# Adjacency-masked cosine attention with linear projection, residual and layer normalisation

A Trainium2 kernel in raw Bass, and a series of changes to it. Each change is traced through the code, then its result is given.

The kernel handles 4096 rows as eight blocks of 512, and each unit computes one 512 by 512 tile of cosines on TensorE from fp16 high and low parts into the four banks of `S`. ScalarE applies tanh and exp into `E`. VectorE and GpSimd multiply by the transposed adjacency in `dT`, while TensorE transposes `E` so that the mirrored tile is served through `xT`; `accD` and `accX` collect the products with `v`, and VectorE adds them into `acc`. Four far units and the four units of block 0 are unrolled, a runtime loop covers blocks 1 to 6, and the four units of block 7 are unrolled with the closing `finish`, `residual` and `variance` steps woven in. Every engine runs its own instruction stream, and only counted semaphores order them.

## The reference

~~~python
import numpy as np
import jax
import jax.numpy as jnp
def _softmax(x, axis=-1):
    return jax.nn.softmax(x, axis=axis)
def _gelu(x):
    return jax.nn.gelu(x, approximate=True)
def _silu(x):
    return jax.nn.silu(x)
def _sigmoid(x):
    return jax.nn.sigmoid(x)
def _layernorm(x, axis=-1, eps=1e-05):
    m = jnp.mean(x, axis=axis, keepdims=True)
    v = jnp.var(x, axis=axis, keepdims=True)
    return (x - m) / jnp.sqrt(v + eps)
def _scatter_add(tgt, idx, src, axis=0):
    return tgt.at[idx].add(src)
def _segment_sum(src, seg, n):
    return jax.ops.segment_sum(src, seg, n)
kernel_name = 'mk_adj_resnorm_d1_adj_r2_68ea5c'
def setup_inputs(seed: int=0):
    np.random.seed(seed)
    _w = jnp.asarray
    def _rec_inputs():
        import jax
        import jax.numpy as jnp
        _gk = jax.random.key(seed)
        x = -0.0005207 + 1.001 * jax.random.normal(jax.random.fold_in(_gk, 1), (4096, 128), jnp.float32)
        _a = jax.random.bernoulli(jax.random.fold_in(_gk, 2), 0.000976562, (4096, 4096))
        _a = jnp.logical_or(_a, jnp.eye(4096, dtype=bool))
        _af = _a.astype(jnp.float32)
        adj = _af
        return (x, adj)
    x, adj = _rec_inputs()
    def _L0_gnn_setup():
        import jax, jax.numpy as jnp
        import numpy as np
        N = 4096
        D_IN = 128
        D_OUT = 128
        key = jax.random.key(seed)
        k_x, k_a, k_w, k_bias = jax.random.split(key, 4)
        x = jax.random.normal(k_x, (N, D_IN), dtype=jnp.float32)
        A_shape = jax.random.randint(k_a, (N, N), 0, 2).astype(jnp.float32)
        A_shape = A_shape.at[jnp.arange(N), jnp.arange(N)].set(1.0)
        lim = 1.0 / np.sqrt(D_IN)
        W = jax.random.uniform(k_w, (D_OUT, D_IN), jnp.float32, -lim, lim)
        bias = jax.random.uniform(k_bias, (D_OUT,), jnp.float32, -lim, lim)
        b = jnp.ones((1,), dtype=jnp.float32)
        return {'x': x, 'A_shape': A_shape, 'W': W, 'bias': bias, 'b': b}
    _L0_gnn_all = _L0_gnn_setup()
    _L0_gnn_in = {k: v for k, v in _L0_gnn_all.items() if k in ('W', 'bias', 'b')}
    del _L0_gnn_all
    return {'x': x, 'adj': adj, 'L0_gnn_W': _L0_gnn_in['W'], 'L0_gnn_bias': _L0_gnn_in['bias'], 'L0_gnn_b': _L0_gnn_in['b']}
def reference(x, adj, L0_gnn_W, L0_gnn_bias, L0_gnn_b):
    import jax
    import jax.numpy as jnp
    def _L0_gnn_ref(x, A_shape, W, bias, b):
        import jax, jax.numpy as jnp
        import numpy as np
        N = 4096
        D_IN = 128
        D_OUT = 128
        y = jnp.linalg.norm(x, axis=-1, keepdims=True)
        A = x @ x.T / (y @ y.T)
        A = A * b
        A = jnp.tanh(A / 8.0) * 8.0
        A = jnp.exp(A) * A_shape
        A = A / jnp.sum(A, axis=-1, keepdims=True)
        x = A @ x
        return x @ W.T + bias
    x = _layernorm(x + _L0_gnn_ref(x, adj, L0_gnn_W, L0_gnn_bias, L0_gnn_b), axis=-1)
    return x
_drawn_inputs = setup_inputs
def setup_inputs(seed=0):
    import zlib
    import numpy as np
    out = dict(_drawn_inputs(seed))
    spreads = {}
    factors = {}
    for name, (base, spread) in spreads.items():
        noise = np.random.default_rng([zlib.crc32(name.encode()), seed]).standard_normal(out[name].shape)
        drawn = base * np.exp(spread * noise) if base else spread * noise
        out[name] = jnp.asarray(drawn.astype(out[name].dtype))
    for name, factor in factors.items():
        out[name] = (out[name] * factor).astype(out[name].dtype)
    return out
~~~

## The kernel

This version passes the check below.

~~~python
import concourse.bass as bass
from concourse import mybir
from contextlib import ExitStack
def adj_attention_layernorm(nc, x, adj, w, bias, b, out):
    fp32 = mybir.dt.float32
    fp16 = mybir.dt.float16
    ALU = mybir.AluOpType
    ACT = mybir.ActivationFunctionType
    AX = mybir.AxisListType
    N, D = x.shape
    P = 128
    Q = 32
    B = 512
    NB = N // B
    C = B // P
    NC = N // P
    F = D - 1
    SPLIT = 2.0 ** 12
    EPS = 1e-5
    WARM = 21
    NEAR = 3
    UNITS = 1 + NEAR
    FAR = NB // 2
    ABLK = 1 + 2 * NEAR
    RING = ABLK
    LOAD = 16 * (P // Q)
    ctx = ExitStack()
    with ctx:
        def sb(name, shape, dt=fp32):
            return ctx.enter_context(nc.sbuf_tensor(name, shape, dt))
        def pb(name, shape, dt=fp32):
            return ctx.enter_context(nc.psum_tensor(name, shape, dt))
        def sem(name):
            return ctx.enter_context(nc.semaphore(name))
        xrow = sb("xrow", [P, NC, D])
        xs = sb("xs", [P, NC, D])
        xhi = sb("xhi", [P, NC, P], fp16)
        xlo = sb("xlo", [P, NC, P], fp16)
        v = sb("v", [P, NC, D])
        acc = sb("acc", [P, N])
        raw = [sb(f"raw{s}", [P, B // Q, P]) for s in range(RING)]
        dT = [sb(f"dT{s}", [P, C, B]) for s in range(2)]
        xT = [sb(f"xT{s}", [P, C, B]) for s in range(2)]
        E = [sb(f"E{s}", [P, C, B]) for s in range(2)]
        vJ = [sb(f"vJ{s}", [P, C, D]) for s in range(2)]
        vI = sb("vI", [P, C, D])
        xsT = [sb(f"xsT{s}", [P, B]) for s in range(2)]
        ident = sb("ident", [P, P])
        restore = sb("restore", [P, D + 1])
        wrow = sb("wrow", [P, P])
        wcT = sb("wcT", [P, P])
        wsum = sb("wsum", [P, 1])
        wmean = sb("wmean", [P, 1])
        bcol = sb("bcol", [P, 1])
        scale = sb("scale", [P, 1])
        biasb = sb("biasb", [P, D])
        ssq = sb("ssq", [P, NC])
        root = sb("root", [P, NC])
        nrm = sb("nrm", [P, NC])
        quo = sb("quo", [P, NC])
        rn = sb("rn", [P, NC])
        vn = sb("vn", [P, NC])
        rs = sb("rs", [P, NC])
        var = sb("var", [P, NC])
        std = sb("std", [P, NC])
        rstd = sb("rstd", [P, NC])
        xmean = sb("xmean", [P, NC])
        epsc = sb("epsc", [P, 1])
        warm = sb("warm", [P, 3])
        y = xs
        squares = [t[:, :, :].rearrange("p c n -> p (c n)").rearrange("p (j c n) -> p j c n", c=C, n=D)
                   for t in (dT[0], dT[1])]
        junk = sb("junk", [P, C, D])
        S = pb("S", [P, C, B])
        ET = [pb(f"ET{s}", [P, B]) for s in range(2)]
        accD = pb("accD", [P, B])
        accX = pb("accX", [P, B])
        s_x = [sem(f"s_x{J}") for J in range(NB)]
        s_raw = [sem(f"s_raw{s}") for s in range(RING)]
        s_vJ = [sem(f"s_vJ{s}") for s in range(2)]
        s_out = sem("s_out")
        s_w = sem("s_w")
        s_b = sem("s_b")
        s_bias = sem("s_bias")
        s_const = sem("s_const")
        s_id = sem("s_id")
        s_sq = sem("s_sq")
        s_ssq = sem("s_ssq")
        s_root = sem("s_root")
        s_eps = sem("s_eps")
        s_warm = sem("s_warm")
        s_nrm = sem("s_nrm")
        s_xs = sem("s_xs")
        s_wT = sem("s_wT")
        s_wc = sem("s_wc")
        s_xT = sem("s_xT")
        s_hi = sem("s_hi")
        s_cpT = sem("s_cpT")
        s_loV = sem("s_loV")
        s_loP = sem("s_loP")
        s_z = sem("s_z")
        s_v = sem("s_v")
        s_S = sem("s_S")
        s_tanh = sem("s_tanh")
        s_E = sem("s_E")
        s_tr = sem("s_tr")
        s_ET = sem("s_ET")
        s_dmV = sem("s_dmV")
        s_dmP = sem("s_dmP")
        s_xm = sem("s_xm")
        s_dagg = sem("s_dagg")
        s_xagg = sem("s_xagg")
        s_addD = sem("s_addD")
        s_addX = sem("s_addX")
        s_vI = sem("s_vI")
        s_scale = sem("s_scale")
        s_xb = sem("s_xb")
        s_xmean = sem("s_xmean")
        s_xc = sem("s_xc")
        s_fT = sem("s_fT")
        s_rs = sem("s_rs")
        s_y = sem("s_y")
        s_ssy = sem("s_ssy")
        s_std = sem("s_std")
        s_rstd = sem("s_rstd")
        s_o = sem("s_o")
        s_o_end = sem("s_o_end")
        block = ctx.enter_context(nc.Block())
        def block_of(J):
            return slice(C * J, C * J + C)
        def bc(t, J, n):
            return t[:, block_of(J)].unsqueeze(2).to_broadcast([P, C, n])
        def pairs_of(t, first, last):
            return t[:, :].rearrange("p (h j c) -> p h j c", h=2, c=C)[:, :, first:last, :]
        ring_uses = [0] * RING
        far_raw = []
        for k in range(2 * FAR):
            ring_uses[(k - 1) % RING] += 1
            far_raw.append(((k - 1) % RING, LOAD * ring_uses[(k - 1) % RING], k))
        def far_unit(k):
            return dict(g=k, I=k, J=k + FAR, pair=True, pairs=k + 1, group=k, opens=True, closes=True, slot=k % 2,
                        raw=far_raw[2 * k:2 * k + 2], early=k < 2)
        def near_unit(I, u, J=None):
            first = 2 * u - 1 if u else 0
            return dict(g=FAR + UNITS * I + u, I=I, J=J if J is not None else (I + u) & (NB - 1) if u else I, pair=u > 0,
                        pairs=FAR + NEAR * I + u, group=FAR + I, opens=u == 0, closes=u == NEAR, slot=u % 2,
                        turn=UNITS // 2 * (I - 1) + u // 2 + u % 2,
                        raw=[(s, (I + ring_uses[s] + 1) * LOAD, 2 * FAR + ABLK * I + s)
                             for s in range(first, first + (2 if u else 1))],
                        new_I=u == 1, vI=I + 1, early=False)
        straight = [far_unit(k) for k in range(FAR)] + [near_unit(0, u) for u in range(UNITS)]
        last = [near_unit(NB - 1, u) for u in range(UNITS)]
        def place_of(t):
            return t["g"] if isinstance(t["g"], int) and t["g"] < FAR + UNITS else None
        def last_place_of(t):
            return t["g"] - last[0]["g"] if isinstance(t["g"], int) and t["g"] >= last[0]["g"] else None
        FINAL = [NEAR + u for u in range(UNITS)] + [0, 1, NB - 1, 2]
        EARLY = UNITS
        early_chunks = slice(C * FINAL[0], C * FINAL[EARLY - 1] + C)
        def final_of(n):
            half = 1 if n < EARLY else n % 2
            return S[:, 2 * half:2 * half + 2, 0:2 * (D + 2)].rearrange("p a (c n) -> p a c n", c=2)
        x_pairs = xrow[:, :, :].rearrange("p (h j c) d -> p h j c d", h=2, c=C)
        def projection_of(k, h):
            return S[:, 2 + h, :] if k else ET[h][:, :]
        def pair_squares(k):
            return squares[k // 2][:, 2 * (k % 2):2 * (k % 2) + 2]
        def run(engine, step):
            for k, t in enumerate(straight):
                step(t, straight[k - 1] if k >= 1 else None, straight[k - 2] if k >= 2 else None)
            J_regs = [engine.alloc_register(f"J{u}") for u in range(1, UNITS)]
            with engine.Fori(1, NB - 1) as I:
                p2, p1 = near_unit(I - 1, UNITS - 2), near_unit(I - 1, UNITS - 1)
                for u in range(UNITS):
                    J = I
                    if u:
                        engine.reg_alu(J_regs[u - 1], I, u, ALU.add)
                        engine.reg_alu(J_regs[u - 1], J_regs[u - 1], NB - 1, ALU.bitwise_and)
                        J = engine.snap(J_regs[u - 1], min_val=0, max_val=NB - 1)
                    t = near_unit(I, u, J)
                    step(t, p1, p2)
                    p2, p1 = p1, t
            line = [near_unit(NB - 2, UNITS - 2), near_unit(NB - 2, UNITS - 1)] + last
            for k in range(2, len(line)):
                step(line[k], line[k - 1], line[k - 2])
        @block.sync
        def _(sp):
            def load_x(k):
                for J in (k, k + FAR):
                    for q in range(P // Q):
                        src = x[J * B + P * q:J * B + P * q + P, :].rearrange("(c r) d -> r c d", r=Q)
                        sp.dma_start(xrow[Q * q:Q * q + Q, block_of(J), :], src).then_inc(s_x[J], 16)
            sp.dma_start(wrow[:, :], w[:, :]).then_inc(s_w, 16)
            load_x(0)
            load_x(1)
            sp.dma_start(bcol[:, :], b.rearrange("(o n) -> o n", o=1).to_broadcast([P, 1])).then_inc(s_b, 16)
            def load(place, rows, cols):
                slot, _, before = place
                if not isinstance(before, int) or before >= RING:
                    sp.wait_ge(s_tr, before - RING + 1)
                for q in range(P // Q):
                    src = adj[bass.ds(rows * B, B), bass.ds(cols * B + P * q, P)]
                    sp.dma_start(raw[slot][Q * q:Q * q + Q, :, :], src.rearrange("(i r) n -> r i n", r=Q)) \
                        .then_inc(s_raw[slot], 16)
            def step(t, p1, p2):
                load(t["raw"][0], t["I"], t["J"])
                if t["pair"]:
                    load(t["raw"][1], t["J"], t["I"])
                if place_of(t) == 0:
                    sp.dma_start(biasb[:, :], bias.rearrange("(o n) -> o n", o=1).to_broadcast([P, D])) \
                        .then_inc(s_bias, 16)
                    for k in range(2, FAR):
                        load_x(k)
            run(sp, step)
            for n, J in enumerate(FINAL):
                if n < NB - 1:
                    sp.wait_ge(s_o, n + 1)
                else:
                    sp.wait_ge(s_o_end, 1)
                for q in range(P // Q):
                    dst = out[J * B + P * q:J * B + P * q + P, :].rearrange("(c r) d -> r c d", r=Q)
                    sp.dma_start(dst, y[Q * q:Q * q + Q, block_of(J), :]).then_inc(s_out, 16)
            sp.wait_ge(s_out, LOAD * NB)
        @block.gpsimd
        def _(pool):
            nc.gpsimd.memset(ident[:, :], 0.0).then_inc(s_id, 1)
            nc.gpsimd.memset(restore[:, :], 0.0).then_inc(s_id, 1)
            pool.wait_ge(s_id, 2)
            nc.gpsimd.affine_select(out=ident[:, :], in_=ident[:, :], compare_op=ALU.not_equal, fill=1.0, base=0,
                                    pattern=[[-1, P]], channel_multiplier=1).then_inc(s_id, 1)
            nc.gpsimd.affine_select(out=restore[:, 0:F], in_=restore[:, 0:F], compare_op=ALU.not_equal, fill=1.0,
                                    base=0, pattern=[[-1, F]], channel_multiplier=1).then_inc(s_id, 1)
            nc.gpsimd.memset(restore[:, F:D], -1.0).then_inc(s_id, 1)
            pool.wait_ge(s_id, 5)
            nc.gpsimd.affine_select(out=restore[:, F:D], in_=restore[:, F:D], compare_op=ALU.not_equal, fill=0.0,
                                    base=-F, pattern=[[0, 1]], channel_multiplier=1).then_inc(s_id, 1)
            nc.gpsimd.affine_select(out=restore[:, D:D + 1], in_=restore[:, D:D + 1], compare_op=ALU.not_equal,
                                    fill=1.0, base=-F, pattern=[[0, 1]], channel_multiplier=1).then_inc(s_id, 1)
            nc.gpsimd.memset(v[:, :, F:D], 1.0).then_inc(s_const, 1)
            nc.gpsimd.memset(acc[:, :], 0.0).then_inc(s_const, 1)
            def lower_part(k):
                pool.wait_ge(s_cpT, 2 * k + 2)
                rows = block_of(k + FAR)
                nc.gpsimd.tensor_tensor(xlo[:, rows, :].rearrange("p c n -> p (c n)"), xsT[1][:, :],
                                        xhi[:, rows, :].rearrange("p c n -> p (c n)"), ALU.subtract) \
                    .then_inc(s_loP, 1)
            def scaled(k):
                pool.wait_ge(s_nrm, 5 * min(k, 2) + 5)
                for J in (k, k + FAR):
                    nc.gpsimd.tensor_tensor(xs[:, block_of(J), :], xrow[:, block_of(J), :], bc(rn, J, D), ALU.mult) \
                        .then_inc(s_xs, 1)
            scaled(1)
            def step(t, p1, p2):
                if place_of(t) is not None and 1 <= place_of(t) < FAR - 1:
                    scaled(place_of(t) + 1)
                pool.wait_ge(s_tr, t["raw"][0][2] + 1)
                pool.wait_ge(s_E, t["g"] * 2 + 2)
                for c in range(C // 2, C):
                    nc.gpsimd.tensor_tensor(dT[t["slot"]][:, c, :], E[t["slot"]][:, c, :], dT[t["slot"]][:, c, :],
                                            ALU.mult).then_inc(s_dmP, 1)
                k = place_of(t)
                if k is not None and k < FAR:
                    if k + 1 < FAR:
                        lower_part(k + 1)
                    pool.wait_ge(s_xs, 2 * k + 2)
                    if k == 0:
                        pool.wait_ge(s_bias, 16)
                    for J in (k, k + FAR):
                        part = xrow[:, block_of(J), :]
                        nc.gpsimd.tensor_tensor(part, part, biasb[:, :].unsqueeze(1).to_broadcast([P, C, D]),
                                                ALU.add).then_inc(s_xb, 1)
                elif k is not None:
                    for n, J in enumerate((k - FAR, k)):
                        pool.wait_ge(s_xmean, 2 * (k - FAR) + n + 1)
                        part = xrow[:, block_of(J), :]
                        nc.gpsimd.tensor_tensor(part, part, bc(xmean, J, D), ALU.subtract).then_inc(s_xc, 1)
            run(pool, step)
            for n, J in enumerate(FINAL[:-1]):
                pool.wait_ge(s_rstd, 1 if n < EARLY else n - EARLY + 2)
                nc.gpsimd.tensor_tensor(y[:, block_of(J), :], y[:, block_of(J), :], bc(rstd, J, D), ALU.mult) \
                    .then_inc(s_o, 1)
        @block.scalar
        def _(act):
            act.wait_ge(s_eps, 1)
            def table_of(func, n):
                nc.scalar.activation(warm[:, n:n + 1], epsc[:, :], func).then_inc(s_warm, 1)
            table_of(ACT.Sqrt, 0)
            def squared(k):
                for J in (k, k + FAR):
                    act.wait_ge(s_x[J], LOAD)
                nc.scalar.activation(pair_squares(k), x_pairs[:, :, k], ACT.Square).then_inc(s_sq, 1)
            def rooted(first, last):
                act.wait_ge(s_ssq, 2 * min(last, 2) + max(last - 2, 0))
                nc.scalar.activation(pairs_of(root, first, last), pairs_of(ssq, first, last), ACT.Sqrt) \
                    .then_inc(s_root, 1)
            def squared_and_summed(k, h):
                J = k + FAR * h
                act.wait_ge(s_x[J], LOAD)
                for c in range(C):
                    m = C * J + c
                    done = nc.scalar.activation(pair_squares(k)[:, h, c], xrow[:, m, :], ACT.Square,
                                                accum_out=ssq[:, m:m + 1])
                done.then_inc(s_ssq, 1)
            squared_and_summed(0, 0)
            squared_and_summed(0, 1)
            rooted(0, 1)
            squared_and_summed(1, 0)
            def operands(k):
                for h in range(2):
                    act.wait_ge(s_xT, 2 * k + h + 1)
                    nc.scalar.activation(xhi[:, block_of(k + FAR * h), :].rearrange("p c n -> p (c n)"),
                                         S[:, h, :], ACT.Copy).then_inc(s_hi, 1)
                    if k >= 1 and h == 0:
                        act.wait_ge(s_z, 2 * k)
                        act.wait_ge(s_loV, k + 1)
                        if k >= 2:
                            act.wait_ge(s_loP, k - 1)
                    nc.scalar.activation(xsT[h][:, :], S[:, h, :], ACT.Copy).then_inc(s_cpT, 1)
            operands(0)
            squared_and_summed(1, 1)
            rooted(1, 2)
            act.wait_ge(s_b, 16)
            nc.scalar.activation(scale[:, :], bcol[:, :], ACT.Copy, scale=1.0 / (8.0 * SPLIT * SPLIT)) \
                .then_inc(s_scale, 1)
            table_of(ACT.Tanh, 1)
            act.wait_ge(s_scale, 1)
            def copy_v(dst, blk, s_done):
                act.dma_start(dst[:, :, :], v[:, bass.ds(blk * C, C), :]).then_inc(s_done, 16)
            def step(t, p1, p2):
                k = place_of(t)
                in_loop = not isinstance(t["g"], int)
                if k == FAR + NEAR - 1:
                    act.wait_ge(s_v, NB)
                    act.wait_ge(s_const, 1)
                    copy_v(vI, 0, s_vI)
                if in_loop and p1["new_I"]:
                    act.wait_ge(s_xagg, p1["pairs"] - 1)
                    copy_v(vI, p1["I"], s_vI)
                if in_loop or k == FAR + NEAR:
                    act.wait_ge(s_dagg, p2["g"] + 1)
                    copy_v(vJ[t["slot"]], t["J"], s_vJ[t["slot"]])
                for h in range(2):
                    half = S[:, 2 * h:2 * h + 2, :]
                    act.wait_ge(s_S, t["g"] * 2 + (h + 1))
                    nc.scalar.activation(half, half, ACT.Tanh, scale=scale[:, :]).then_inc(s_tanh, 1)
                    if h == 0 and not t["early"]:
                        act.wait_ge(s_dmV, p2["g"] * 2 + 2)
                        act.wait_ge(s_dmP, p2["g"] * 2 + 2)
                        act.wait_ge(s_ET, p2["pairs"] * C)
                    act.wait_ge(s_tanh, t["g"] * 2 + (h + 1))
                    nc.scalar.activation(E[t["slot"]][:, 2 * h:2 * h + 2, :], half, ACT.Exp, scale=8.0) \
                        .then_inc(s_E, 1)
                if k == 0:
                    squared(2)
                if k is not None and k + 1 < FAR:
                    operands(k + 1)
                if k == 0:
                    squared(3)
                    rooted(2, FAR)
                    table_of(ACT.Tanh, 2)
                if k is not None and k >= FAR:
                    for n, J in enumerate((k - FAR, k)):
                        before = 2 * (k - FAR) + n
                        act.wait_ge(s_xb, before + 1)
                        if before >= 1:
                            act.wait_ge(s_xmean, before)
                        for m in range(C * J, C * J + C):
                            done = nc.scalar.activation(junk[:, m % C, :], xrow[:, m, :], ACT.Copy, scale=1.0 / D,
                                                        accum_out=xmean[:, m:m + 1])
                        done.then_inc(s_xmean, 1)
                if last_place_of(t) is not None:
                    variance(last_place_of(t))
            def variance(n):
                if n == 0:
                    act.wait_ge(s_xmean, NB)
                else:
                    act.wait_ge(s_ssy, n)
                act.wait_ge(s_y, n + 1)
                for m in range(C * FINAL[n], C * FINAL[n] + C):
                    done = nc.scalar.activation(junk[:, m % C, :], y[:, m, :], ACT.Square, accum_out=var[:, m:m + 1])
                done.then_inc(s_ssy, 1)
            def deviation(n, chunks):
                act.wait_ge(s_ssy, n + 1)
                nc.scalar.activation(std[:, chunks], var[:, chunks], ACT.Sqrt, scale=1.0 / D, bias=epsc[:, :]) \
                    .then_inc(s_std, 1)
            run(act, step)
            deviation(EARLY - 1, early_chunks)
            for n in range(EARLY, NB):
                variance(n)
                deviation(n, block_of(FINAL[n]))
        @block.vector
        def _(dve):
            def summed(k):
                dve.wait_ge(s_sq, k - 1)
                nc.vector.tensor_reduce(pairs_of(ssq, k, k + 1)[:, :, 0], pair_squares(k), axis=AX.X, op=ALU.add) \
                    .then_inc(s_ssq, 1)
            def norms(first, last):
                part = lambda t: pairs_of(t, first, last)
                n = 5 * first
                dve.wait_ge(s_root, first + 1)
                nc.vector.reciprocal(part(quo), part(root)).then_inc(s_nrm, 1)
                dve.wait_ge(s_nrm, n + 1)
                nc.vector.tensor_tensor(part(quo), part(quo), part(ssq), ALU.mult).then_inc(s_nrm, 1)
                dve.wait_ge(s_nrm, n + 2)
                nc.vector.tensor_tensor(part(quo), part(quo), part(root), ALU.add).then_inc(s_nrm, 1)
                dve.wait_ge(s_nrm, n + 3)
                nc.vector.tensor_scalar(part(vn), part(quo), 0.5 / SPLIT, None, ALU.mult).then_inc(s_nrm, 1)
                dve.wait_ge(s_nrm, n + 4)
                nc.vector.reciprocal(part(rn), part(vn)).then_inc(s_nrm, 1)
            def lower_part(k, h=0):
                dve.wait_ge(s_cpT, 2 * k + h + 1)
                rows = block_of(k + FAR * h)
                nc.vector.tensor_tensor(xlo[:, rows, :].rearrange("p c n -> p (c n)"), xsT[h][:, :],
                                        xhi[:, rows, :].rearrange("p c n -> p (c n)"), ALU.subtract) \
                    .then_inc(s_loV, 1)
            def projected(k):
                for h in range(2):
                    J = k + FAR * h
                    dve.wait_ge(s_z, 2 * k + h + 1)
                    nc.vector.tensor_tensor(v[:, block_of(J), 0:F],
                                            projection_of(k, h).rearrange("p (c n) -> p c n", n=D)[:, :, 0:F],
                                            bc(vn, J, F), ALU.mult).then_inc(s_v, 1)
            nc.vector.memset(epsc[:, :], EPS).then_inc(s_eps, 1)
            dve.wait_ge(s_wT, 1)
            nc.vector.tensor_reduce(wsum[:, :], accD[:, 0:P], axis=AX.X, op=ALU.add).then_inc(s_wc, 1)
            dve.wait_ge(s_wc, 1)
            nc.vector.tensor_scalar(wmean[:, :], wsum[:, :], 1.0 / D, None, ALU.mult).then_inc(s_wc, 1)
            dve.wait_ge(s_wc, 2)
            nc.vector.tensor_scalar(wcT[:, :], accD[:, 0:P], wmean[:, 0:1], None, ALU.subtract).then_inc(s_wc, 1)
            norms(0, 1)
            dve.wait_ge(s_nrm, 5)
            for J in (0, FAR):
                nc.vector.tensor_tensor(xs[:, block_of(J), :], xrow[:, block_of(J), :], bc(rn, J, D), ALU.mult) \
                    .then_inc(s_xs, 1)
            lower_part(0)
            lower_part(0, 1)
            norms(1, 2)
            projected(0)
            dve.wait_ge(s_const, 2)
            def transposes(place, dst):
                slot, arrived, _ = place
                dve.wait_ge(s_raw[slot], arrived)
                nc.vector.transpose(dst[:, :, :].rearrange("p c (k q r) -> p c q k r", q=P // Q, r=Q),
                                    raw[slot][:, :, :].rearrange("p i (c r) -> p c i r", r=Q)).then_inc(s_tr, 1)
            def add(total, rows, done):
                part = acc[:, bass.ds(rows * B, B)]
                nc.vector.tensor_tensor(part, total[:, :], part, ALU.add).then_inc(done, 1)
            def add_d(p):
                dve.wait_ge(s_dagg, p["g"] + 1)
                dve.wait_ge(s_addX, p["pairs"] - 1)
                if not isinstance(p["group"], int) or p["group"] > 0:
                    dve.wait_ge(s_addD, p["group"])
                add(accD, p["I"], s_addD)
            def add_x(p):
                dve.wait_ge(s_xagg, p["pairs"])
                if not isinstance(p["pairs"], int) or p["pairs"] > 1:
                    dve.wait_ge(s_addX, p["pairs"] - 1)
                    dve.wait_ge(s_addD, p["group"])
                add(accX, p["J"], s_addX)
            def adds(p):
                if p["closes"]:
                    add_d(p)
                if p["pair"]:
                    add_x(p)
            def residual(n):
                J = FINAL[n]
                sums = final_of(n)[:, :, :, D]
                if n == 0:
                    dve.wait_ge(s_xc, NB)
                dve.wait_ge(s_fT, n + 1)
                nc.vector.reciprocal(rs[:, block_of(J)].rearrange("p (a c) -> p a c", a=2), sums).then_inc(s_rs, 1)
                dve.wait_ge(s_rs, n + 1)
                for c in range(C):
                    m = C * J + c
                    done = nc.vector.scalar_tensor_tensor(y[:, m, :], final_of(n)[:, c // 2, c % 2, 0:D],
                                                          rs[:, m:m + 1], xrow[:, m, :], ALU.mult, ALU.add)
                done.then_inc(s_y, 1)
            def reciprocal_of_std(count, chunks):
                dve.wait_ge(s_std, count)
                nc.vector.reciprocal(rstd[:, chunks], std[:, chunks]).then_inc(s_rstd, 1)
            def step(t, p1, p2):
                s = t["slot"]
                if place_of(t) == 1:
                    norms(2, FAR)
                if place_of(t) in (0, 1):
                    dve.wait_ge(s_ssq, 2 * t["g"] + 4)
                if not t["early"]:
                    dve.wait_ge(s_dagg, p2["g"] + 1)
                transposes(t["raw"][0], dT[s])
                if p2 is not None:
                    adds(p2)
                if t["pair"]:
                    if not t["early"]:
                        dve.wait_ge(s_xagg, p2["pairs"])
                    transposes(t["raw"][1], xT[s])
                dve.wait_ge(s_E, t["g"] * 2 + 1)
                dve.wait_ge(s_tr, t["raw"][-1][2] + 1)
                for c in range(C // 2):
                    nc.vector.tensor_tensor(dT[s][:, c, :], E[s][:, c, :], dT[s][:, c, :], ALU.mult) \
                        .then_inc(s_dmV, 1)
                k = place_of(t)
                n = last_place_of(t)
                if n == 0:
                    residual(n)
                if t["pair"]:
                    for c in range(C):
                        if c == 2 and k == 0:
                            summed(2)
                        if c == 2 and k is not None and k + 1 < FAR:
                            lower_part(k + 1)
                        if c == 2 and k == 0:
                            summed(3)
                        if c == 2 and k is not None and k + 1 < FAR:
                            projected(k + 1)
                        if c == 2 and n is not None:
                            residual(n)
                        dve.wait_ge(s_ET, (t["pairs"] - 1) * C + (c + 1))
                        nc.vector.tensor_tensor(xT[s][:, c, :], ET[c % 2][:, :], xT[s][:, c, :], ALU.mult) \
                            .then_inc(s_xm, 1)
            run(dve, step)
            adds(last[-2])
            reciprocal_of_std(1, early_chunks)
            residual(EARLY)
            residual(EARLY + 1)
            reciprocal_of_std(2, block_of(FINAL[EARLY]))
            add_d(last[-1])
            residual(EARLY + 2)
            reciprocal_of_std(3, block_of(FINAL[EARLY + 1]))
            add_x(last[-1])
            reciprocal_of_std(4, block_of(FINAL[EARLY + 2]))
            residual(EARLY + 3)
            end = block_of(FINAL[-1])
            reciprocal_of_std(5, end)
            dve.wait_ge(s_rstd, 5)
            nc.vector.tensor_tensor(y[:, end, :], y[:, end, :], bc(rstd, FINAL[-1], D), ALU.mult).then_inc(s_o_end, 1)
        @block.tensor
        def _(pe):
            pe.wait_ge(s_id, 7)
            pe.wait_ge(s_w, 16)
            nc.tensor.transpose(accD[:, 0:P], wrow[:, :], ident[:, :]).then_inc(s_wT, 1)
            for n in range(WARM):
                nc.tensor.matmul(accX[:, 0:P], ident[:, :], ident[:, :], start=n == 0, stop=n == WARM - 1)
            def transpose_x(k):
                if k >= 1:
                    pe.wait_ge(s_E, 2 * k)
                for h in range(2):
                    pe.wait_ge(s_xs, 2 * k + h + 1)
                    for c in range(C):
                        done = nc.tensor.transpose(S[:, h, P * c:P * c + P], xs[:, C * (k + FAR * h) + c, :],
                                                   ident[:, :])
                    done.then_inc(s_xT, 1)
            def project(k):
                if k == 0:
                    pe.wait_ge(s_wc, 3)
                for h in range(2):
                    pe.wait_ge(s_cpT, 2 * k + h + 1)
                    for c in range(C):
                        done = nc.tensor.matmul(projection_of(k, h)[:, P * c:P * c + P], xsT[h][:, P * c:P * c + P],
                                                wcT[:, :], start=True, stop=True)
                    done.then_inc(s_z, 1)
            transpose_x(0)
            project(0)
            def by_block(part):
                return part[:, :, :].rearrange("p (j c) n -> p j (c n)", c=C)
            def cosines(t):
                k = place_of(t)
                if k is not None and k < FAR:
                    pe.wait_ge(s_cpT, 2 * k + 2)
                    pe.wait_ge(s_loV, k + 2)
                    if k >= 1:
                        pe.wait_ge(s_loP, k)
                for c in range(C):
                    if k is not None and 1 <= k < FAR and c == 2:
                        pe.wait_ge(s_v, 2 * k + 2)
                    if last_place_of(t) is not None and last_place_of(t) >= 1 and c == 2:
                        pe.wait_ge(s_y, last_place_of(t))
                    if not (isinstance(t["g"], int) and t["g"] == 0) and c % 2 == 0:
                        pe.wait_ge(s_E, t["g"] * 2 - 1 + c // 2)
                    for n, (left, right) in enumerate(((xhi, xhi), (xhi, xlo), (xlo, xhi))):
                        done = nc.tensor.matmul(S[:, c, :], by_block(left)[:, t["J"], P * c:P * c + P],
                                                by_block(right)[:, t["I"], :],
                                                start=n == 0, stop=n == 2)
                    if c % 2:
                        done.then_inc(s_S, 1)
            def reads_v(p):
                return place_of(p) is not None or last_place_of(p) is not None
            def aggregate_d(p):
                direct = reads_v(p)
                if not direct:
                    pe.wait_ge(s_vJ[p["slot"]], (p["turn"] + 1) * 16)
                if p["opens"] and not (isinstance(p["group"], int) and p["group"] == 0):
                    pe.wait_ge(s_addD, p["group"])
                for c in range(C):
                    if c == 0:
                        pe.wait_ge(s_dmV, p["g"] * 2 + 2)
                    if c == C // 2:
                        pe.wait_ge(s_dmP, p["g"] * 2 + 2)
                    v_of_J = v[:, C * p["J"] + c, :] if direct else vJ[p["slot"]][:, c, :]
                    done = nc.tensor.matmul(accD[:, :], v_of_J, dT[p["slot"]][:, c, :],
                                            start=p["opens"] and c == 0, stop=p["closes"] and c == C - 1)
                done.then_inc(s_dagg, 1)
            def aggregate_x(p, h):
                direct = reads_v(p)
                if h == 0:
                    if not direct:
                        pe.wait_ge(s_vI, p["vI"] * 16)
                    if not isinstance(p["pairs"], int) or p["pairs"] > 1:
                        pe.wait_ge(s_addX, p["pairs"] - 1)
                    pe.wait_ge(s_xm, p["pairs"] * C)
                for c in range(2 * h, 2 * h + 2):
                    v_of_I = v[:, C * p["I"] + c, :] if direct else vI[:, c, :]
                    done = nc.tensor.matmul(accX[:, :], v_of_I, xT[p["slot"]][:, c, :],
                                            start=c == 0, stop=c == C - 1)
                if h == 1:
                    done.then_inc(s_xagg, 1)
            def transpose_E(t, h):
                pe.wait_ge(s_E, t["g"] * 2 + 2)
                if place_of(t) == 0:
                    pe.wait_ge(s_v, 2)
                    pe.wait_ge(s_const, 1)
                for k in range(2 * h, 2 * h + 2):
                    if k < 2:
                        if isinstance(t["pairs"], int) and t["pairs"] == 1:
                            pass
                        else:
                            pe.wait_ge(s_xm, (t["pairs"] - 1) * C - (1 - k))
                    else:
                        pe.wait_ge(s_xm, (t["pairs"] - 1) * C + (k - 1))
                    for c in range(C):
                        done = nc.tensor.transpose(ET[k % 2][:, P * c:P * c + P],
                                                   E[t["slot"]][:, c, P * k:P * k + P], ident[:, :])
                    done.then_inc(s_ET, 1)
            def finish(n):
                J = FINAL[n]
                if n < EARLY:
                    pe.wait_ge(s_E, last[n]["g"] * 2 + 2)
                    pe.wait_ge(s_addX, FAR + NEAR * J)
                    pe.wait_ge(s_addD, FAR + J + 1)
                elif n < NB - 2:
                    pe.wait_ge(s_addX, last[n - EARLY + 1]["pairs"])
                elif n == NB - 2:
                    pe.wait_ge(s_addD, last[-1]["group"] + 1)
                else:
                    pe.wait_ge(s_addX, last[-1]["pairs"])
                if n >= EARLY + 1:
                    pe.wait_ge(s_y, max(n - 1, EARLY))
                for c in range(C):
                    m = C * J + c
                    done = nc.tensor.matmul(final_of(n)[:, c // 2, c % 2, 0:D + 1], acc[:, P * m:P * m + P],
                                            restore[:, :], start=True, stop=True)
                done.then_inc(s_fT, 1)
            def step(t, p1, p2):
                cosines(t)
                if p1 is not None:
                    aggregate_d(p1)
                k = place_of(t)
                more = k is not None and k + 1 < FAR
                n = last_place_of(t)
                for h in range(2):
                    if more and h == 1:
                        project(k + 1)
                    if n == 0 and h == 1:
                        finish(n)
                    if t["pair"]:
                        transpose_E(t, h)
                    if n is not None and n >= 1 and h == 0:
                        finish(n)
                    if more and h == 0:
                        transpose_x(k + 1)
                    if p1 is not None and p1["pair"]:
                        aggregate_x(p1, h)
            run(pe, step)
            finish(EARLY)
            aggregate_d(last[-1])
            finish(EARLY + 1)
            aggregate_x(last[-1], 0)
            finish(EARLY + 2)
            aggregate_x(last[-1], 1)
            finish(EARLY + 3)
def kernel(x, adj, L0_gnn_W, L0_gnn_bias, L0_gnn_b):
    import numpy as np
    import concourse.bacc as bacc
    from concourse.bass_utils import run_bass_kernel_spmd
    nc = bacc.Bacc("TRN2", target_bir_lowering=False, num_devices=1)
    arrays = dict(x=x, adj=adj, w=L0_gnn_W, bias=L0_gnn_bias, b=L0_gnn_b)
    arrays = {f"in_{k}": np.ascontiguousarray(a) for k, a in arrays.items()}
    ins = [nc.dram_tensor(k, a.shape, mybir.dt.from_np(a.dtype), kind="ExternalInput").ap() for k, a in arrays.items()]
    out = nc.dram_tensor("out", x.shape, mybir.dt.float32, kind="ExternalOutput").ap()
    adj_attention_layernorm(nc, *ins, out)
    return run_bass_kernel_spmd(nc, [arrays], core_ids=[0]).results[0]["out"]
~~~

## The check

Each version is built for the chip and then run in the instruction-level simulator with its race detector on. The run must end, and the outputs must be finite and agree with the reference within bounds. A version can fail by a data race (a PSUM bank conflict among them), a semaphore race, a deadlock, NaN or inf, wrong values, a read of memory that it has not written, or a refusal by the build. The simulator fills memory that was never written with NaN and refuses most reads of bytes that still belong to an earlier tile.

## Change 1, to the kernel above

~~~diff
--- before.py
+++ after.py
@@ -112,6 +112,7 @@
         s_xagg = sem("s_xagg")
         s_addD = sem("s_addD")
         s_addX = sem("s_addX")
+        s_add_end = sem("s_add_end")
         s_vI = sem("s_vI")
         s_scale = sem("s_scale")
         s_xb = sem("s_xb")
@@ -125,6 +126,7 @@
         s_rstd = sem("s_rstd")
         s_o = sem("s_o")
         s_o_end = sem("s_o_end")
+        s_out_pool = sem("s_out_pool")
         block = ctx.enter_context(nc.Block())
         def block_of(J):
             return slice(C * J, C * J + C)
@@ -183,6 +185,10 @@
             line = [near_unit(NB - 2, UNITS - 2), near_unit(NB - 2, UNITS - 1)] + last
             for k in range(2, len(line)):
                 step(line[k], line[k - 1], line[k - 2])
+        def store(engine, J, s_done):
+            for q in range(P // Q):
+                dst = out[J * B + P * q:J * B + P * q + P, :].rearrange("(c r) d -> r c d", r=Q)
+                engine.dma_start(dst, y[Q * q:Q * q + Q, block_of(J), :]).then_inc(s_done, 16)
         @block.sync
         def _(sp):
             def load_x(k):
@@ -217,10 +223,10 @@
                     sp.wait_ge(s_o, n + 1)
                 else:
                     sp.wait_ge(s_o_end, 1)
-                for q in range(P // Q):
-                    dst = out[J * B + P * q:J * B + P * q + P, :].rearrange("(c r) d -> r c d", r=Q)
-                    sp.dma_start(dst, y[Q * q:Q * q + Q, block_of(J), :]).then_inc(s_out, 16)
-            sp.wait_ge(s_out, LOAD * NB)
+                if n != EARLY - 1:
+                    store(sp, J, s_out)
+            sp.wait_ge(s_out, LOAD * (NB - 1))
+            sp.wait_ge(s_out_pool, LOAD)
         @block.gpsimd
         def _(pool):
             nc.gpsimd.memset(ident[:, :], 0.0).then_inc(s_id, 1)
@@ -279,6 +285,9 @@
                 pool.wait_ge(s_rstd, 1 if n < EARLY else n - EARLY + 2)
                 nc.gpsimd.tensor_tensor(y[:, block_of(J), :], y[:, block_of(J), :], bc(rstd, J, D), ALU.mult) \
                     .then_inc(s_o, 1)
+                if n == EARLY - 1:
+                    pool.wait_ge(s_o, EARLY)
+                    store(pool, J, s_out_pool)
         @block.scalar
         def _(act):
             act.wait_ge(s_eps, 1)
@@ -375,8 +384,9 @@
                     act.wait_ge(s_xmean, NB)
                 else:
                     act.wait_ge(s_ssy, n)
-                act.wait_ge(s_y, n + 1)
-                for m in range(C * FINAL[n], C * FINAL[n] + C):
+                for c in range(C):
+                    m = C * FINAL[n] + c
+                    act.wait_ge(s_y, C * n + c + 1)
                     done = nc.scalar.activation(junk[:, m % C, :], y[:, m, :], ACT.Square, accum_out=var[:, m:m + 1])
                 done.then_inc(s_ssy, 1)
             def deviation(n, chunks):
@@ -472,9 +482,8 @@
                 dve.wait_ge(s_rs, n + 1)
                 for c in range(C):
                     m = C * J + c
-                    done = nc.vector.scalar_tensor_tensor(y[:, m, :], final_of(n)[:, c // 2, c % 2, 0:D],
-                                                          rs[:, m:m + 1], xrow[:, m, :], ALU.mult, ALU.add)
-                done.then_inc(s_y, 1)
+                    nc.vector.scalar_tensor_tensor(y[:, m, :], final_of(n)[:, c // 2, c % 2, 0:D], rs[:, m:m + 1],
+                                                   xrow[:, m, :], ALU.mult, ALU.add).then_inc(s_y, 1)
             def reciprocal_of_std(count, chunks):
                 dve.wait_ge(s_std, count)
                 nc.vector.reciprocal(rstd[:, chunks], std[:, chunks]).then_inc(s_rstd, 1)
@@ -526,7 +535,11 @@
             add_d(last[-1])
             residual(EARLY + 2)
             reciprocal_of_std(3, block_of(FINAL[EARLY + 1]))
-            add_x(last[-1])
+            dve.wait_ge(s_xagg, last[-1]["pairs"])
+            dve.wait_ge(s_addX, last[-1]["pairs"] - 1)
+            for c in range(C):
+                part = acc[:, B * FINAL[-1] + P * c:B * FINAL[-1] + P * c + P]
+                nc.vector.tensor_tensor(part, accX[:, P * c:P * c + P], part, ALU.add).then_inc(s_add_end, 1)
             reciprocal_of_std(4, block_of(FINAL[EARLY + 2]))
             residual(EARLY + 3)
             end = block_of(FINAL[-1])
~~~

The change signals `s_y` once per chunk in `residual`, splits the last `accX` add into four slices signalled on `s_add_end`, and issues one block's output store from the GpSimd queue. Two things are to be checked: whether every `s_y` threshold in `cosines` and `finish` stands for a completed `residual`, and whether the wait in `finish(NB - 1)` is met by the final adds into `acc`.

`residual` now raises `s_y` once for each of its `C = 4` chunks, so `residual(0)` alone takes it from 0 to 4. In `cosines`, `pe.wait_ge(s_y, last_place_of(t))` still asks for 1 in the unit with `last_place_of(t) == 1`, and the matmul after it at `c == 2` writes `S[:, 2, :]`. `final_of(0)` lies in `S[:, 2:4]`, and chunks 0 and 1 of `residual(0)` are both read from `S[:, 2]`. A count of 1 covers chunk 0 only. The `s_E` wait beside it counts exponentials that never wait for `residual(0)`.

TensorE may therefore write that bank while VectorE reads chunk 1. The Trainium skill's page "PSUM — Partial Sum Buffer" calls this a collision even at disjoint columns. The thresholds 4 to 6 in `finish` are short too, since `residual(3)` ends at 16.

The last adds raise `s_add_end`, so `s_addX` stops at 27, while `finish(NB - 1)` waits for `last[-1]["pairs"] = 28`. That wait would never end, but it is TensorE's last call, so the data race is met first.

Verdict: it fails with a data race.

Result: the version failed with a data race.

~~~text
PsumBankConflict: PSUM bank conflict (core 0): PE WRITE(S) and the earlier DVE READ(S) both use PSUM bank 2, partitions 0-31, and nothing orders them: the earlier instruction is DVE instruction #297 and engine PE is only synchronized with DVE instructions through #296. Two engines may not access one 2048-byte PSUM bank within the same 32-partition quadrant at the same time, reads included and whether or not their bytes overlap (here partitions 0-127 on DVE and 0-127 on PE): the bank is one single-ported RAM per partition and the hardware does not arbitrate. On trn2 the NEFF runs to completion and NRT reports TRAINIUM_NC_ERROR_TYPE_PSUM_COLLISION (NRT_EXEC_COMPLETED_WITH_ERR, code 1004), a colliding read can return corrupted data and a colliding Activation or DVE write is mostly dropped; measured for every pairing of a PE write, an Activation read or write and a DVE read or write in one block, clean across quadrants and across banks. Order the two with a semaphore wait, or put them on different banks. (neuron-cc's scheduler fences such pairs, in a pass concourse does not run; Tile serializes the accesses to each PSUM bank.)
[cut]
~~~

## Change 2, to the kernel above

~~~diff
--- before.py
+++ after.py
@@ -483,7 +483,7 @@
                 if place_of(t) == 1:
                     norms(2, FAR)
                 if place_of(t) in (0, 1):
-                    dve.wait_ge(s_ssq, 2 * t["g"] + 4)
+                    dve.wait_ge(s_ssq, 2 * t["g"] + 2)
                 if not t["early"]:
                     dve.wait_ge(s_dagg, p2["g"] + 1)
                 transposes(t["raw"][0], dT[s])
@@ -560,8 +560,8 @@
                     done.then_inc(s_z, 1)
             transpose_x(0)
             project(0)
-            def by_block(part):
-                return part[:, :, :].rearrange("p (j c) n -> p j (c n)", c=C)
+            def moving(part, blk):
+                return part[:, bass.ds(blk * C, C), :].rearrange("p c n -> p (c n)")
             def cosines(t):
                 k = place_of(t)
                 if k is not None and k < FAR:
@@ -577,8 +577,7 @@
                     if not (isinstance(t["g"], int) and t["g"] == 0) and c % 2 == 0:
                         pe.wait_ge(s_E, t["g"] * 2 - 1 + c // 2)
                     for n, (left, right) in enumerate(((xhi, xhi), (xhi, xlo), (xlo, xhi))):
-                        done = nc.tensor.matmul(S[:, c, :], by_block(left)[:, t["J"], P * c:P * c + P],
-                                                by_block(right)[:, t["I"], :],
+                        done = nc.tensor.matmul(S[:, c, :], left[:, t["J"] * C + c, :], moving(right, t["I"]),
                                                 start=n == 0, stop=n == 2)
                     if c % 2:
                         done.then_inc(s_S, 1)
~~~

The change lowers the `s_ssq` threshold in the vector `step` and replaces `by_block` with direct chunk indexing and a `moving` helper in `cosines`. Two things are to be checked: whether all use of `dT[0]` and `dT[1]` as `squares` scratch has ended before `transposes` overwrites them, and whether the new operands select the same chunks of `xhi` and `xlo`, for register-held indices too.

`squares` gives pairs 0 and 1 the two halves of `dT[0]`, and pairs 2 and 3 those of `dT[1]`. ScalarE raises `s_ssq` four times for pairs 0 and 1; `summed(2)` and `summed(3)` raise it to 6. In unit 0 the wait is now 2, but VectorE has already run `norms(1, 2)`, which waits for `s_root` at 2. `rooted(1, 2)` gives that count only after waiting for `s_ssq` at 4, so all four square passes into `dT[0]` have ended. In unit 1 the wait is 4, yet `norms(2, FAR)` stands directly before it and waits for `s_root` at 3. `rooted(2, FAR)` waits for 6, so both reductions out of `dT[1]` have ended.

`xhi` and `xlo` hold 32 chunks of 128 columns. `by_block(left)[:, t["J"], P * c:P * c + P]` starts at column `512 * J + 128 * c`, as does chunk `4 * J + c`. `moving` takes four chunks from `4 * I`, the 512 columns from `512 * I`. In the loop `I` is 1 to 6 and `J` is 0 to 7, so the chunk index stays within 31, and register arithmetic of this form already serves `copy_v` and `load`.

Verdict: it passes the check.

Result: the version passed the check.

## Change 3, to the kernel above

~~~diff
--- before.py
+++ after.py
@@ -112,6 +112,7 @@
         s_xagg = sem("s_xagg")
         s_addD = sem("s_addD")
         s_addX = sem("s_addX")
+        s_add_end = sem("s_add_end")
         s_vI = sem("s_vI")
         s_scale = sem("s_scale")
         s_xb = sem("s_xb")
@@ -125,6 +126,7 @@
         s_rstd = sem("s_rstd")
         s_o = sem("s_o")
         s_o_end = sem("s_o_end")
+        s_out_pool = sem("s_out_pool")
         block = ctx.enter_context(nc.Block())
         def block_of(J):
             return slice(C * J, C * J + C)
@@ -183,6 +185,10 @@
             line = [near_unit(NB - 2, UNITS - 2), near_unit(NB - 2, UNITS - 1)] + last
             for k in range(2, len(line)):
                 step(line[k], line[k - 1], line[k - 2])
+        def store(engine, J, s_done):
+            for q in range(P // Q):
+                dst = out[J * B + P * q:J * B + P * q + P, :].rearrange("(c r) d -> r c d", r=Q)
+                engine.dma_start(dst, y[Q * q:Q * q + Q, block_of(J), :]).then_inc(s_done, 16)
         @block.sync
         def _(sp):
             def load_x(k):
@@ -217,10 +223,10 @@
                     sp.wait_ge(s_o, n + 1)
                 else:
                     sp.wait_ge(s_o_end, 1)
-                for q in range(P // Q):
-                    dst = out[J * B + P * q:J * B + P * q + P, :].rearrange("(c r) d -> r c d", r=Q)
-                    sp.dma_start(dst, y[Q * q:Q * q + Q, block_of(J), :]).then_inc(s_out, 16)
-            sp.wait_ge(s_out, LOAD * NB)
+                if n != EARLY - 1:
+                    store(sp, J, s_out)
+            sp.wait_ge(s_out, LOAD * (NB - 1))
+            sp.wait_ge(s_out_pool, LOAD)
         @block.gpsimd
         def _(pool):
             nc.gpsimd.memset(ident[:, :], 0.0).then_inc(s_id, 1)
@@ -279,6 +285,9 @@
                 pool.wait_ge(s_rstd, 1 if n < EARLY else n - EARLY + 2)
                 nc.gpsimd.tensor_tensor(y[:, block_of(J), :], y[:, block_of(J), :], bc(rstd, J, D), ALU.mult) \
                     .then_inc(s_o, 1)
+                if n == EARLY - 1:
+                    pool.wait_ge(s_o, EARLY)
+                    store(pool, J, s_out_pool)
         @block.scalar
         def _(act):
             act.wait_ge(s_eps, 1)
@@ -375,8 +384,9 @@
                     act.wait_ge(s_xmean, NB)
                 else:
                     act.wait_ge(s_ssy, n)
-                act.wait_ge(s_y, n + 1)
-                for m in range(C * FINAL[n], C * FINAL[n] + C):
+                for c in range(C):
+                    m = C * FINAL[n] + c
+                    act.wait_ge(s_y, C * n + c + 1)
                     done = nc.scalar.activation(junk[:, m % C, :], y[:, m, :], ACT.Square, accum_out=var[:, m:m + 1])
                 done.then_inc(s_ssy, 1)
             def deviation(n, chunks):
@@ -472,9 +482,8 @@
                 dve.wait_ge(s_rs, n + 1)
                 for c in range(C):
                     m = C * J + c
-                    done = nc.vector.scalar_tensor_tensor(y[:, m, :], final_of(n)[:, c // 2, c % 2, 0:D],
-                                                          rs[:, m:m + 1], xrow[:, m, :], ALU.mult, ALU.add)
-                done.then_inc(s_y, 1)
+                    nc.vector.scalar_tensor_tensor(y[:, m, :], final_of(n)[:, c // 2, c % 2, 0:D], rs[:, m:m + 1],
+                                                   xrow[:, m, :], ALU.mult, ALU.add).then_inc(s_y, 1)
             def reciprocal_of_std(count, chunks):
                 dve.wait_ge(s_std, count)
                 nc.vector.reciprocal(rstd[:, chunks], std[:, chunks]).then_inc(s_rstd, 1)
@@ -526,7 +535,11 @@
             add_d(last[-1])
             residual(EARLY + 2)
             reciprocal_of_std(3, block_of(FINAL[EARLY + 1]))
-            add_x(last[-1])
+            dve.wait_ge(s_xagg, last[-1]["pairs"])
+            dve.wait_ge(s_addX, last[-1]["pairs"] - 1)
+            for c in range(C):
+                part = acc[:, B * FINAL[-1] + P * c:B * FINAL[-1] + P * c + P]
+                nc.vector.tensor_tensor(part, accX[:, P * c:P * c + P], part, ALU.add).then_inc(s_add_end, 1)
             reciprocal_of_std(4, block_of(FINAL[EARLY + 2]))
             residual(EARLY + 3)
             end = block_of(FINAL[-1])
@@ -573,7 +586,7 @@
                     if k is not None and 1 <= k < FAR and c == 2:
                         pe.wait_ge(s_v, 2 * k + 2)
                     if last_place_of(t) is not None and last_place_of(t) >= 1 and c == 2:
-                        pe.wait_ge(s_y, last_place_of(t))
+                        pe.wait_ge(s_y, C * last_place_of(t))
                     if not (isinstance(t["g"], int) and t["g"] == 0) and c % 2 == 0:
                         pe.wait_ge(s_E, t["g"] * 2 - 1 + c // 2)
                     for n, (left, right) in enumerate(((xhi, xhi), (xhi, xlo), (xlo, xhi))):
@@ -640,12 +653,12 @@
                     pe.wait_ge(s_addX, last[n - EARLY + 1]["pairs"])
                 elif n == NB - 2:
                     pe.wait_ge(s_addD, last[-1]["group"] + 1)
-                else:
-                    pe.wait_ge(s_addX, last[-1]["pairs"])
                 if n >= EARLY + 1:
-                    pe.wait_ge(s_y, max(n - 1, EARLY))
+                    pe.wait_ge(s_y, C * max(n - 1, EARLY))
                 for c in range(C):
                     m = C * J + c
+                    if n == NB - 1:
+                        pe.wait_ge(s_add_end, c + 1)
                     done = nc.tensor.matmul(final_of(n)[:, c // 2, c % 2, 0:D + 1], acc[:, P * m:P * m + P],
                                             restore[:, :], start=True, stop=True)
                 done.then_inc(s_fT, 1)
~~~

The change signals `s_y` per chunk with rescaled tensor-engine thresholds, splits the last `accX` add into slices that `finish` awaits through `s_add_end`, and stores one block from the GpSimd queue. Two things are to be checked: whether each `s_y` threshold covers the chunks of `y` or `S` it guards, and whether each `s_add_end` wait covers the `acc` slice that the next matmul reads.

Each `residual` raises `s_y` four times, so `residual(n)` ends at `4 * n + 4`. In `cosines`, `C * last_place_of(t)` asks for 4, 8 and 12 before writing banks 2 and 3 of `S`, which `residual(0)`, `(1)` and `(2)` read. In `finish`, `C * max(n - 1, EARLY)` gives 16, 20 and 24 for n = 5, 6, 7. These reuse halves 1, 0 and 1, last read by `residual(3)`, `(4)` and `(5)`. In `variance`, `C * n + c + 1` is exactly chunk `c`, since VectorE's queue is strict FIFO, as the Trainium skill's page "PSUM — Partial Sum Buffer" states.

`last[-1]["J"]` is `(7 + 3) & 7 = 2`, equal to `FINAL[-1]`. Slice `c` of the last add covers `acc` columns `1024 + 128 * c` onward, and `finish(7)` reads those columns after `s_add_end` at `c + 1`. The adds follow `add_d(last[-1])`, which waited for `s_addD` at 11, and `s_addX` at 27 covers earlier adds. No remaining wait on `s_addX` asks for 28.

GpSimd stores block 6 after `s_o` at 4; `sp` awaits 448 on `s_out` and 64 on `s_out_pool`.

Verdict: it passes the check.

Result: the version passed the check.

## Change 4, on top of change 3

~~~diff
--- before.py
+++ after.py
@@ -223,10 +223,10 @@
                     sp.wait_ge(s_o, n + 1)
                 else:
                     sp.wait_ge(s_o_end, 1)
-                if n != EARLY - 1:
-                    store(sp, J, s_out)
-            sp.wait_ge(s_out, LOAD * (NB - 1))
-            sp.wait_ge(s_out_pool, LOAD)
+                for q in range(P // Q):
+                    dst = out[J * B + P * q:J * B + P * q + P, :].rearrange("(c r) d -> r c d", r=Q)
+                    sp.dma_start(dst, y[Q * q:Q * q + Q, block_of(J), :]).then_inc(s_out, 16)
+            sp.wait_ge(s_out, LOAD * NB)
         @block.gpsimd
         def _(pool):
             nc.gpsimd.memset(ident[:, :], 0.0).then_inc(s_id, 1)
@@ -285,9 +285,6 @@
                 pool.wait_ge(s_rstd, 1 if n < EARLY else n - EARLY + 2)
                 nc.gpsimd.tensor_tensor(y[:, block_of(J), :], y[:, block_of(J), :], bc(rstd, J, D), ALU.mult) \
                     .then_inc(s_o, 1)
-                if n == EARLY - 1:
-                    pool.wait_ge(s_o, EARLY)
-                    store(pool, J, s_out_pool)
         @block.scalar
         def _(act):
             act.wait_ge(s_eps, 1)
~~~

The change returns the store of block `FINAL[EARLY - 1]` from the GpSimd queue to the sync queue and waits for all stores on `s_out`, leaving `store` and `s_out_pool` unused. Two things are to be checked: whether the sync engine's `s_o` wait covers that block's final multiply into `y`, and whether the increments of `s_out` total exactly `LOAD * NB` once every store lands.

GpSimd multiplies the blocks of `FINAL[:-1]` by `rstd` in order and raises `s_o` once for each. The fourth, at `n == EARLY - 1 == 3`, is `FINAL[3] = 6`. In the sync program `n = 3` takes the branch `n < NB - 1` and waits for `s_o` at `n + 1 = 4` before its four stores of block 6. The Trainium skill's page "GPSIMD Engine Reference" states that an instruction completes only when reads and writes are done on all eight cores, and that a core begins the next one after its share of the current one. The fourth count therefore stands for a `y` block fully written. VectorE and ScalarE have finished with that block earlier, since the multiply waits for `s_rstd`.

Every `n` from 0 to 7 now issues four stores on `sp`, each adding 16 to `s_out`. The total is `8 * 4 * 16 = 512`, and `LOAD * NB` is `64 * 8 = 512`, so the closing wait needs every store to land and can be met. `s_out_pool` is neither raised nor awaited, and nothing calls `store`; GpSimd loses only the four stores and a wait on its own `s_o`.

Verdict: it passes the check.

Result: the version passed the check.
